# A change to a kernel

A Trainium2 kernel in raw Bass. Each change is traced through the code before it is run; then its result is given, and at the end why.

## The inputs

From the reference program:

~~~python
kernel_name = 'mk_adj_preln_d2_adj_r2_fb5e5c'
~~~

The reference program's inputs, by name, type and shape:

~~~text
x: float32 [128, 64, 256]
adj: float32 [64, 64]
L0_gnn_Wq: float32 [256, 256]
L0_gnn_Wk: float32 [256, 256]
L0_gnn_Wv: float32 [256, 256]
L1_gnn_w3_w: float32 [256, 512]
L1_gnn_w3_b: float32 [256]
L1_gnn_u3_w: float32 [256, 256]
L1_gnn_u3_b: float32 [256]
L1_gnn_w4_w: float32 [256, 512]
L1_gnn_w4_b: float32 [256]
L1_gnn_w5_w: float32 [256, 512]
L1_gnn_w5_b: float32 [256]
L1_gnn_u5_w: float32 [256, 256]
L1_gnn_u5_b: float32 [256]
~~~

## The kernel

This version passes the check below. Parts that the changes do not touch are left out, as marked.

~~~python
import concourse.bass as bass
from concourse import mybir
from contextlib import ExitStack
def gated_graph_kernel(nc, x, adj, adj_t, wq, wk, wv_t, w3_t, b3, u3_t, bu3, w4_t, b4, w5_t, b5,
                       u5_t, bu5, out):
    f32 = mybir.dt.float32
    f32r = mybir.dt.float32r
    ALU = mybir.AluOpType
    ACT = mybir.ActivationFunctionType
    P = 128
    B, N, D = x.shape
    C = D // P
    Q = 4
    T = Q * P
    G = B * N // T
    PAIRS = G // 2
    EPS = 1e-5
    K = 32
# ... lines 19 to 27 stand in the diff
        return TOK_START.index(name) if name in TOK_START else FEA_START.index(name)
    def use_in_round(name, i):
        if name in TOK_ROUND:
            return i * len(TOK_ROUND) + (len(TOK_START) + TOK_ROUND.index(name))
        return i * len(FEA_ROUND) + (len(FEA_START) + FEA_ROUND.index(name))
    def use_in_end(name):
        if name == "final 0":
            return len(TOK_START) + (PAIRS - 1) * len(TOK_ROUND)
        return len(FEA_START) + (PAIRS - 1) * len(FEA_ROUND) + FEA_END.index(name)
    ctx = ExitStack()
    with ctx:
        def sb(name, shape, dt=f32):
# ... lines 40 to 46 stand in the diff
        mask = sb("mask", [P, Q, P])
        ident = sb("ident", [P, P])
        ones = sb("ones", [P, 1])
# ... lines 50 to 55 left out
        x_s = [sb(f"x_s{s}", [P, Q, D]) for s in range(2)]
        resid = [sb(f"resid{s}", [P, Q, D]) for s in range(2)]
        h0 = [sb(f"h0{s}", [P, Q, D]) for s in range(2)]
# ... lines 59 to 61 left out
        h_hi = [sb(f"h_hi{s}", [P, C, T], f32r) for s in range(2)]
        h_lo = [sb(f"h_lo{s}", [P, C, T], f32r) for s in range(2)]
# ... lines 64 to 76 left out
        hx = sb("hx", [P, Q, D])
        hx_back = sb("hx_back", [P, BL, Q, C, K])
        hxT = sb("hxT", [P, C, T])
        hxT_hi = sb("hxT_hi", [P, C, T], f32r)
        hxT_lo = sb("hxT_lo", [P, C, T], f32r)
        q_s = sb("q_s", [P, C, T])
        v_hi = sb("v_hi", [P, Q, D], f32r)
        v_lo = sb("v_lo", [P, Q, D], f32r)
        S = sb("S", [P, Q, P])
        S_hi = sb("S_hi", [P, Q, P], f32r)
        S_lo = sb("S_lo", [P, Q, P], f32r)
# ... lines 88 to 96 left out
        raw = {"w3": r_s, "w4": z_s, "w5": c_s}
# ... lines 98 to 100 left out
        sum4 = o_s[0][:, 2:4, :].rearrange("p a b -> p (a b)")
        sumz = o_s[1][:, 0:2, :].rearrange("p a b -> p (a b)")
        sum5 = o_s[1][:, 2:4, :].rearrange("p a b -> p (a b)")
        gate = ctx.enter_context(nc.psum_tensor("gate", [P, C, T], f32))
        cand = ctx.enter_context(nc.psum_tensor("cand", [P, C, T], f32))
        tok = ctx.enter_context(nc.psum_tensor("tok", [P, Q, D], f32))
        fea = ctx.enter_context(nc.psum_tensor("fea", [P, C, T], f32))
        tokT = tok[:].rearrange("p (c a) d -> p c (a d)", c=C)
        feaS = fea[:, 0, :].rearrange("p (q n) -> p q n", n=P)
        HQ = Q // 2
        hx_trip = nc.dram_tensor("hx_trip", (2, P, Q * D), f32, kind="Internal").ap()
        h0_trip = nc.dram_tensor("h0_trip", (2, P, Q * D), f32, kind="Internal").ap()
        h_trip = nc.dram_tensor("h_trip", (P, Q * D), f32, kind="Internal").ap()
# ... lines 114 to 120 stand in the diff
        sum3_ready = sem("sum3_ready")
        m_full, w_sum, w_hi_ready, w_lo_ready, bias_ready = (
            sem("m_full"), sem("w_sum"), sem("w_hi_ready"), sem("w_lo_ready"), sem("bias_ready"))
        tok_full, fea_full, fea_taken = sem("tok_full"), sem("fea_full"), sem("fea_taken")
        tok_taken = sem("tok_taken")
        h_is_turned, h_out, h_in, t_ready = sem("h_is_turned"), sem("h_out"), sem("h_in"), sem("t_ready")
        final_ready = sem("final_ready")
        norm_full, norm_taken = sem("norm_full"), sem("norm_taken")
        r_full, z_full, c_full = sem("r_full"), sem("z_full"), sem("c_full")
        r_ready, z_ready, c_ready = sem("r_ready"), sem("z_ready"), sem("c_ready")
        rh_ready, rh_hi_ready, rh_lo_ready = sem("rh_ready"), sem("rh_hi_ready"), sem("rh_lo_ready")
        diff_ready, prod_ready, upd_ready = sem("diff_ready"), sem("prod_ready"), sem("upd_ready")
        h_hi_ready, a_hi_ready = sem("h_hi_ready"), sem("a_hi_ready")
        h_lo_ready = sem("h_lo_ready")
        h_new_ready = sem("h_new_ready")
# ... lines 136 to 141 left out
        hx_ready, h0_ready = sem("hx_ready"), sem("h0_ready")
        hxT_hi_ready, v_hi_ready = sem("hxT_hi_ready"), sem("v_hi_ready")
        hx_out, hx_in, hxT_turned, hxT_lo_ready = sem("hx_out"), sem("hx_in"), sem("hxT_turned"), sem("hxT_lo_ready")
        hxT_copied = sem("hxT_copied")
        h0_out, h0_in, h_lo_new = sem("h0_out"), sem("h0_in"), sem("h_lo_new")
        h0_plain = sem("h0_plain")
        S_hi_ready, S_lo_ready = sem("S_hi_ready"), sem("S_lo_ready")
# ... lines 149 to 152 left out
        def graph_pair(q):
            return slice(q * P, (q + 1) * P)
# ... lines 155 to 157 left out
        def _(sp):
            def load_x(g, s):
                sp.dma_start(x_s[s][:], x_g[g]).then_inc(x_in[s], 16)
# ... lines 161 to 172 left out
            def turn_h0(g, s):
                sp.wait_ge(h0_ready, Q * (g + 1))
                sp.dma_start(h0_trip[s], h0_blk[:].rearrange("p q d -> p (q d)")).then_inc(h0_out, 16)
                sp.wait_ge(h0_out, 16 * (g - 1))
                blocks_back(h0_back, h0_trip[s], h0_in)
            def turn_state(w, final_of=None):
                sp.wait_ge(h_is_turned, 2 * w)
                sp.dma_start(h_trip, h_turned[:].rearrange("p a q c f -> p (a q c f)")).then_inc(h_out, 16)
                if final_of is not None:
                    sp.wait_ge(final_ready, final_of + 1)
                sp.wait_ge(h_out, 16 * w + 16)
                blocks_back(h_back, h_trip, h_in)
# ... lines 185 to 210 stand in the diff
                turn_state(6 * i + 1)
                sp.wait_ge(resid_ready, 2 * i + 2)
                load_x(2 * i + 3, 1)
# ... lines 214 to 240 left out
        def _(pool):
# ... lines 242 to 252 left out
            def inverse_norm(taken, count):
                pool.wait_ge(taken, count)
                nc.gpsimd.tensor_tensor(rnorm[:], norm2[:], minus_half[:], ALU.pow).then_inc(rnorm_ready, 1)
            def h0_in_order(g, s):
# ... lines 257 to 259 left out
                for q in range(Q):
                    last = nc.gpsimd.tensor_copy(h0[s][:, q, :].rearrange("p (c b f) -> p c b f", c=C, b=BL),
                                                 h0_b[:, :, :, :, q])
                last.then_inc(h0_plain, 1)
            def keep_resid(g, s, final_of=None):
                pool.wait_ge(h0_ready, Q * (g + 1))
                if final_of is not None:
                    pool.wait_ge(final_ready, final_of + 1)
                pool.wait_ge(fence_done[2], g)
                nc.gpsimd.tensor_tensor(fence[:, 2:3], ones[:], ones[:], ALU.mult).then_inc(fence_done[2], 1)
                nc.gpsimd.tensor_copy(resid[s][:], x_s[s][:]).then_inc(resid_ready, 1)
# ... lines 271 to 291 stand in the diff
                keep_resid(2 * i + 2, 0, 2 * i)
                pool.wait_ge(h_is_turned, 12 * i + 14)
                keep_resid(2 * i + 3, 1, 2 * i + 1)
        @block.tensor
        def _(pe):
            def product(dst, lhs, rhs, start, stop):
                (l_hi, l_lo), (r_hi, r_lo) = lhs, rhs
                nc.tensor.matmul(dst, l_hi, r_hi, start=start, stop=False, skip_group_check=True)
                nc.tensor.matmul(dst, l_hi, r_lo, start=False, stop=False, skip_group_check=True)
                return nc.tensor.matmul(dst, l_lo, r_hi, start=False, stop=stop, skip_group_check=True)
            def weight(n, c, o):
                return W_hi[n][:, c, o * P:(o + 1) * P], W_lo[n][:, c, o * P:(o + 1) * P]
            def linear(dst, n, o, hi, lo, start, stop):
                for c in range(C):
                    last = product(dst, weight(n, c, o), (hi[:, c, :], lo[:, c, :]),
                                   start and c == 0, stop and c == C - 1)
                return last
            def tok_wait(n, b):
                if isinstance(n, int) and n == 0:
                    return
                pe.wait_ge(tok_taken, 2 * n + (b - 1))
            def tok_done(n):
                pe.wait_ge(tok_taken, 2 * n + 2)
            def fea_wait(n, b):
# ... lines 316 to 339 stand in the diff
                            last = product(tok[:, q, :], (hxT_hi[:, c, graph_pair(q)], hxT_lo[:, c, graph_pair(q)]),
                                           (W_hi["v"][:, c, :], W_lo["v"][:, c, :]), c == 0, c == C - 1)
                    last.then_inc(tok_full, 1)
            def scores(n, n_q):
                pe.wait_ge(fea_taken, 2 * n_q + 2)
                fea_wait(n, 0)
                fea_wait(n, 1)
                for q in range(Q):
                    for c in range(C):
                        last = nc.tensor.matmul(feaS[:, q, :], hxT[:, c, graph_pair(q)], q_s[:, c, graph_pair(q)],
                                                start=c == 0, stop=c == C - 1)
                last.then_inc(fea_full, 2)
            def norm_products(dst):
                for b in range(HQ):
                    two = sq[:, 2 * b:2 * b + 2, :].rearrange("p q n -> p (q n)")
                    last = nc.tensor.matmul(dst[:, 2 * b:2 * b + 2], two, of_half[:], start=True, stop=True)
                return last
            def norms_start(g, n_fea):
                pe.wait_ge(sq_ready, g + 1)
                fea_wait(n_fea, 1)
                last = norm_products(fea[:, 1, 0:Q])
# ... lines 361 to 369 stand in the diff
                pe.wait_ge(v_hi_ready, 2 * g + 2)
                tok_done(n_v)
                for b in range(2):
                    tok_wait(n_tok, b)
                    for q in range(HQ * b, HQ * b + HQ):
                        last = product(tok[:, q, :], (S_hi[:, q, :], S_lo[:, q, :]),
                                       (v_hi[:, q, :], v_lo[:, q, :]), True, True)
                    last.then_inc(tok_full, 1)
            def transpose_state(w, o, n):
                pe.wait_ge(upd_ready, 2 * w)
                for b in range(2):
                    tok_wait(n, b)
                    for q in range(HQ * b, HQ * b + HQ):
                        for c in range(C):
                            last = nc.tensor.transpose(tok[:, q, c * P:(c + 1) * P], h[o][:, c, graph_pair(q)], ident[:])
                    last.then_inc(tok_full, 1)
            def adjacency(c, src, n):
                fea_wait(n, c)
                for q in range(Q):
# ... lines 389 to 406 stand in the diff
                    for o in range(C):
                        last = product(gate[:, o, :], weight("w4", c, o), (a_hi[s][:, c, :], a_lo[s][:, c, :]),
                                       False, c == C - 1)
                        if c == C - 1:
# ... lines 411 to 423 stand in the diff
                    if o == 1 and norm is not None:
                        pe.wait_ge(norm_taken, norm)
                    linear(cand[:, o, :], "w5", o, a_hi[s], a_lo[s], True, False)
            def candidate_rh(w, s):
                if isinstance(w, int) and w == 0:
                    pe.wait_ge(w_lo_ready, len(names))
                pe.wait_ge(rh_hi_ready, 2 * w + 2)
                pe.wait_ge(rh_lo_ready, 2 * w + 2)
                for o in range(C):
                    linear(cand[:, o, :], "u5", o, rh_hi, rh_lo, False, True).then_inc(c_full, 1)
            def window(i, k, use, attention=True, new=True):
# ... lines 435 to 437 left out
                elif attention and k == 5:
                    weighted_sum(2 * i + 3, use("sum Y"), use("v Y"))
                if k == 0:
                    pe.wait_ge(h_lo_new, 4 * i + 2)
                elif k == 1:
# ... lines 443 to 450 stand in the diff
                    values(2 * i + 2, use("v X"))
                    scores(use("rel X"), use("q X"))
                elif attention and k == 4:
# ... lines 454 to 470 left out
                if attention and k == 2:
                    norms(2 * i + 2, w)
                elif attention and k == 4:
                    norms(2 * i + 3, w)
# ... lines 475 to 514 stand in the diff
                for k in (1, 2, 3, 4, 5):
                    window(i, k, lambda name: use_in_round(name, i))
                window(i + 1, 0, lambda name: use_in_round(name, i))
# ... lines 518 to 522 left out
        def _(act):
            def copy(dst, src):
                return nc.scalar.activation(dst, src, ACT.Copy)
            def tok_wait(n, b):
# ... lines 527 to 534 stand in the diff
                dst, done = (hx, hx_ready) if n == 0 else (h0[s], h0_ready)
                dst_b = hx_b if n == 0 else h0_b
                for q in range(Q):
                    out, src = dst[:, q, :], x_s[s][:, q, :]
                    if in_blocks:
                        out = dst_b[:, :, :, :, q]
# ... lines 541 to 562 stand in the diff
            def split_state(w, o):
                for c in range(C):
                    act.wait_ge(upd_ready, 2 * w + (c - 1))
                    copy(h_hi[o][:, c, :], h[o][:, c, :]).then_inc(h_hi_ready, 1)
            def take_back(w):
                act.wait_ge(h_in, 16 * BL * w)
                for c in range(C):
                    copy(t_s[:, :, c * P:(c + 1) * P].rearrange("p q (b f) -> p q b f", b=BL),
                         h_back[:, :, :, c, :].rearrange("p b q f -> p q b f")).then_inc(t_ready, 1)
# ... lines 572 to 581 stand in the diff
                    copy(h_hi[s][:, c, :], h[s][:, c, :]).then_inc(h_hi_ready, 1)
            def reset_sigmoid(w):
                for c in range(C):
# ... lines 585 to 598 left out
            def candidate_tanh(w):
                for c in range(C):
                    act.wait_ge(c_full, 2 * w + (c + 1))
                    nc.scalar.activation(c_s[:, c, :], cand[:, c, :], ACT.Tanh,
                                         bias=b_c[:, c:c + 1]).then_inc(c_ready, 1)
            def window(i, k, use, attention=True, new=True):
# ... lines 605 to 628 left out
                else:
                    update_sigmoid(w)
                    if k in (1, 2, 4):
# ... lines 632 to 641 stand in the diff
                    split_a(o, 1, use("adj %d" % k))
            n = use_in_start
# ... lines 644 to 679 stand in the diff
                window(i + 1, 0, lambda name: use_in_round(name, i))
            for k in (1, 2, 3, 4):
                window(PAIRS - 1, k, use_in_end, attention=False)
            window(PAIRS - 1, 5, use_in_end, attention=False, new=False)
        @block.vector
        def _(dve):
            def sub(dst, a, b):
                return nc.vector.tensor_tensor(dst, a, b, ALU.subtract)
            def tok_wait(n, b):
                dve.wait_ge(tok_full, 2 * n + (b + 1))
            def fea_wait(n, b):
                dve.wait_ge(fea_full, 2 * n + (b + 1))
            def split_weight(n, name, src):
                dve.wait_ge(w_hi_ready, n)
                sub(W_lo[name][:].rearrange("p c n -> p (c n)"), src,
                    W_hi[name][:].rearrange("p c n -> p (c n)")).then_inc(w_lo_ready, 1)
            def statistics(n, g, s, at):
                if n == 0:
# ... lines 698 to 705 stand in the diff
                for q in range(Q):
                    nc.vector.bn_aggr(mv[n][:, q, :], bn[n][:, q, :]).then_inc(mv_ready[n], 1)
                dve.wait_ge(mv_ready[n], Q * (g + 1))
                nc.vector.tensor_scalar(vare[n][:], mv[n][:, :, 1], EPS, None, ALU.add).then_inc(vare_ready[n], 1)
            def shifts(n, g):
# ... lines 711 to 722 stand in the diff
                dve.wait_ge(hx_in, 16 * BL * (g - 1))
                for c in range(C):
                    turn(hxT, hx_back[:, :, :, c, :], c).then_inc(hxT_turned, 1)
            def split_hx(g):
# ... lines 727 to 738 stand in the diff
                    sub(v_lo[:, part, :], tok[:, part, :], v_hi[:, part, :]).then_inc(tok_taken, 1)
            def mask_scores(n):
                fea_wait(n, 1)
                nc.vector.tensor_tensor(S[:], feaS, mask[:], ALU.mult).then_inc(fea_taken, 2)
            def split_S(g):
                dve.wait_ge(S_hi_ready, g + 1)
                sub(S_lo[:], S[:], S_hi[:]).then_inc(S_lo_ready, 1)
            def norms_by_token(src):
                for e in range(2):
                    for a in range(2):
                        last = nc.vector.tensor_copy(norm2[half(e), :].rearrange("p (b a) -> p b a", a=2)[:, :, a],
                                                     src[half(a), :].rearrange("p (b e) -> p b e", e=2)[:, :, e])
                return last
            def take_norm_start(n):
                fea_wait(n, 1)
                norms_by_token(fea[:, 1, 0:Q]).then_inc(fea_taken, 2)
            def take_norm(count):
                dve.wait_ge(norm_full, count)
                norms_by_token(cand[:, 1, 0:Q]).then_inc(norm_taken, 1)
# ... lines 758 to 765 left out
            def split_state(w, o):
                for c in range(C):
                    dve.wait_ge(h_hi_ready, 2 * w + (c + 3))
                    sub(h_lo[o][:, c, :], h[o][:, c, :], h_hi[o][:, c, :]).then_inc(h_lo_ready, 1)
            def split_a(v, s, c):
                dve.wait_ge(a_hi_ready, 2 * v + (c + 1))
                sub(a_lo[s][:, c, :], fea[:, c, :], a_hi[s][:, c, :]).then_inc(fea_taken, 1)
            def turn_h0(g, s):
                dve.wait_ge(h0_in, 16 * BL * (g - 1))
                for c in range(C):
                    turn(h[s], h0_back[:, :, :, c, :], c).then_inc(h_new_ready, 1)
            def split_new(v, s):
# ... lines 778 to 788 stand in the diff
                for b in range(2):
                    part = slice(HQ * b, HQ * b + HQ)
                    tok_wait(n, b)
                    nc.vector.tensor_tensor(o_s[s][:, part, :], tok[:, part, :], resid[s][:, part, :],
                                            ALU.add).then_inc(tok_taken, 1)
# ... lines 794 to 830 left out
            def split_rh(w):
                for c in range(C):
                    dve.wait_ge(rh_hi_ready, 2 * w + (c + 1))
                    sub(rh_lo[:, c, :], rh[:, c, :], rh_hi[:, c, :]).then_inc(rh_lo_ready, 1)
            def window(i, k, use, attention=True, new=True):
# ... lines 836 to 844 stand in the diff
                    dve.wait_ge(h_new_ready, 4 * i + 4)
                    reset_state(w, s)
                    if attention:
# ... lines 848 to 907 left out
                else:
                    final(2 * i - 2, 0, w - 1, i - 1)
                    dve.wait_ge(h_new_ready, 4 * i + 2)
# ... lines 911 to 916 left out
            n = use_in_start
            dve.sem_inc(h_lo_new, 4)
# ... lines 919 to 973 stand in the diff
                    window(i, k, lambda name: use_in_round(name, i))
                window(i + 1, 0, lambda name: use_in_round(name, i))
# ... lines 976 to 1005 left out
~~~

## The check

Each version is built for the chip and then run in the instruction-level simulator with its race detector on. The run must end, and the outputs must be finite and agree with the reference within bounds. A version can fail by a data race, a semaphore race, a deadlock, NaN or inf, wrong values, a read of memory that it has not written, or a refusal by the build. The simulator fills memory that was never written with NaN and refuses most reads of bytes that still belong to an earlier tile.

## Change 1, to the kernel above

~~~diff
--- before.py
+++ after.py
@@ -19,9 +19,9 @@
     BL = P // K
     x_g = x.rearrange("b n d -> (b n) d").rearrange("(g q p) d -> g p q d", q=Q, p=P)
     out_g = out.rearrange("b n d -> (b n) d").rearrange("(g q p) d -> g p q d", q=Q, p=P)
-    TOK_START = ["split x 0", "v 0", "split x 1", "sum 0", "v 1", "new first", "sum 1", "new 0"]
+    TOK_START = ["split x 0", "v 0", "sum 0", "v 1", "sum 1", "new 0"]
     TOK_ROUND = ["v X", "sum X", "v Y", "sum Y"]
-    FEA_START = ["q 0", "rel 0", "norm 0", "q 1", "rel 1", "adj first", "norm 1", "adj 0"]
+    FEA_START = ["q 0", "rel 0", "norm 0", "q 1", "rel 1", "adj first", "adj 0"]
     FEA_ROUND = ["adj 1", "q X", "rel X", "adj 2", "adj 3", "q Y", "rel Y", "adj 4", "adj 5", "adj 0"]
     FEA_END = ["adj 1", "adj 2", "adj 3", "adj 4"]
     def use_in_start(name):
@@ -40,7 +40,7 @@
             return ctx.enter_context(nc.sbuf_tensor(name, shape, dt))
         def sem(name):
             return ctx.enter_context(nc.semaphore(name))
-        names = ("m", "v", "u3", "w4", "wz", "w5", "u5")
+        names = ("m", "v", "u3", "w4", "w5", "wz", "u5")
         W_hi = {n: sb(f"W_hi_{n}", [P, C, D], f32r) for n in names}
         W_lo = {n: sb(f"W_lo_{n}", [P, C, D], f32r) for n in names}
         adjT = sb("adjT", [P, P])
@@ -114,7 +114,10 @@
         def blocks(t):
             return t[:].rearrange("p q d -> p (q d)").rearrange("p (b q c f) -> p c b f q", b=BL, q=Q, c=C)
         hx_b, h0_b = blocks(hx), blocks(h0_blk)
-        attn_w_in, adj_in, gate_w_in, bias_in = sem("attn_w_in"), sem("adj_in"), sem("gate_w_in"), sem("bias_in")
+        x_first = [sem("x_first0"), sem("x_first1")]
+        qk_in, v_w_in, mask_in, adj_in, bias_in = sem("qk_in"), sem("v_w_in"), sem("mask_in"), sem("adj_in"), sem("bias_in")
+        gate_w_in = {n: sem(f"{n}_in") for n in ("w4", "u3", "w5", "w3", "u5")}
+        m_hi_ready, turned_full, turned_taken = sem("m_hi_ready"), sem("turned_full"), sem("turned_taken")
         x_in = [sem("x_in0"), sem("x_in1")]
         stored = [sem("stored0"), sem("stored1")]
         const_zero, const_ready = sem("const_zero"), sem("const_ready")
@@ -185,26 +188,36 @@
             for s in range(2):
                 sp.sem_inc(stored[s], 16)
             sp.sem_inc(h_out, 16)
-            load_x(0, 0)
+            sp.sem_inc(x_in[0], 16)
+            for b in range(2):
+                part = slice(HQ * b, HQ * b + HQ)
+                sp.dma_start(x_s[0][:, part, :], x_g[0][:, part, :]).then_inc(x_first[b], 16)
             sp.dma_start(raw["q"].rearrange("p (c n) -> p c n", c=C),
-                         wq.rearrange("(c p) n -> p c n", p=P)).then_inc(attn_w_in, 16)
+                         wq.rearrange("(c p) n -> p c n", p=P)).then_inc(qk_in, 16)
             sp.dma_start(raw["k"].rearrange("p (c n) -> p c n", c=C),
-                         wk.rearrange("(c p) n -> p c n", p=P)).then_inc(attn_w_in, 16)
+                         wk.rearrange("(c p) n -> p c n", p=P)).then_inc(qk_in, 16)
+            load_x(1, 1)
             sp.dma_start(raw["v"].rearrange("p (c n) -> p c n", c=C),
-                         wv_t.rearrange("(c p) n -> p c n", p=P)).then_inc(attn_w_in, 16)
-            load_x(1, 1)
+                         wv_t.rearrange("(c p) n -> p c n", p=P)).then_inc(v_w_in, 16)
+            def load_w(name, src):
+                sp.dma_start(raw[name][:].rearrange("p a (c n) -> p (a c) n", n=D),
+                             src.rearrange("(c p) n -> p c n", p=P)).then_inc(gate_w_in[name], 16)
+            def load_u(name, src):
+                sp.dma_start(raw[name].rearrange("p (c n) -> p c n", c=C),
+                             src.rearrange("(c p) n -> p c n", p=P)).then_inc(gate_w_in[name], 16)
+            load_w("w4", w4_t)
+            load_u("u3", u3_t)
             sp.wait_ge(const_zero, 1)
             for e in range(2):
                 part = slice(e * N, (e + 1) * N)
+                for q in range(Q):
+                    sp.dma_start(mask[part, q, part], adj).then_inc(mask_in, 16)
+            load_w("w5", w5_t)
+            load_w("w3", w3_t)
+            for e in range(2):
+                part = slice(e * N, (e + 1) * N)
                 sp.dma_start(adjT[part, part], adj_t).then_inc(adj_in, 16)
-                for q in range(Q):
-                    sp.dma_start(mask[part, q, part], adj).then_inc(adj_in, 16)
-            for name, src in (("w4", w4_t), ("w3", w3_t), ("w5", w5_t)):
-                sp.dma_start(raw[name][:].rearrange("p a (c n) -> p (a c) n", n=D),
-                             src.rearrange("(c p) n -> p c n", p=P)).then_inc(gate_w_in, 16)
-            for name, src in (("u3", u3_t), ("u5", u5_t)):
-                sp.dma_start(raw[name].rearrange("p (c n) -> p c n", c=C),
-                             src.rearrange("(c p) n -> p c n", p=P)).then_inc(gate_w_in, 16)
+            load_u("u5", u5_t)
             for n, src in enumerate((b3, bu3, b4, b5, bu5)):
                 sp.dma_start(b_in[:, n, :], src).then_inc(bias_in, 16)
             def round_of(i, more=True):
@@ -271,21 +284,22 @@
             nc.gpsimd.tensor_tensor(fence[:, 4:5], ones[:], ones[:], ALU.mult).then_inc(fence_done[3], 1)
             n = use_in_start
             inverse_std(0, 0)
+            pool.wait_ge(hx_ready, Q)
             inverse_std(0, 1)
             inverse_norm(fea_taken, 2 * n("norm 0") + 2)
             inverse_std(1, 0)
-            inverse_norm(fea_taken, 2 * n("norm 1") + 2)
+            inverse_norm(norm_taken, 1)
             keep_resid(0, 0)
             inverse_std(1, 1)
             keep_resid(1, 1)
             with pool.Fori(0, PAIRS - 1) as i:
                 inverse_std(0, 2 * i + 2)
                 inverse_std(0, 2 * i + 3)
-                inverse_norm(norm_taken, 2 * i + 1)
+                inverse_norm(norm_taken, 2 * i + 2)
                 inverse_std(1, 2 * i + 2)
                 pool.wait_ge(h_is_turned, 12 * i + 8)
                 h0_in_order(2 * i + 2, 0)
-                inverse_norm(norm_taken, 2 * i + 2)
+                inverse_norm(norm_taken, 2 * i + 3)
                 inverse_std(1, 2 * i + 3)
                 pool.wait_ge(h_is_turned, 12 * i + 12)
                 h0_in_order(2 * i + 3, 1)
@@ -316,24 +330,36 @@
                 if isinstance(n, int) and n == 0:
                     return
                 pe.wait_ge(fea_taken, 2 * n + (b - 1))
-            def transpose_hx(g, n):
-                pe.wait_ge(hx_ready, Q * (g + 1))
-                for c in range(C):
-                    tok_wait(n, c)
-                    for q in range(Q):
-                        last = nc.tensor.transpose(tokT[:, c, graph_pair(q)], hx[:, q, c * P:(c + 1) * P], ident[:])
-                    last.then_inc(tok_full, 1)
-            def queries(g, n, n_hx=None):
+            def transpose_hx(g, dst, full):
+                for q in range(Q):
+                    pe.wait_ge(hx_ready, Q * g + q + 1)
+                    for c in range(C):
+                        last = nc.tensor.transpose(dst[:, c, graph_pair(q)], hx[:, q, c * P:(c + 1) * P], ident[:])
+                        if q == Q - 1:
+                            last.then_inc(full, 1)
+            def queries_start(g, n, lo_ready):
+                for o in range(C):
+                    fea_wait(n, o)
+                    for c in range(C):
+                        pe.wait_ge(hxT_hi_ready, 2 * g + (c + 1))
+                        nc.tensor.matmul(fea[:, o, :], weight("m", c, o)[0], hxT_hi[:, c, :], start=c == 0, stop=False,
+                                         skip_group_check=True)
+                    for c in range(C):
+                        nc.tensor.matmul(fea[:, o, :], weight("m", c, o)[1], hxT_hi[:, c, :], start=False, stop=False,
+                                         skip_group_check=True)
+                    for c in range(C):
+                        pe.wait_ge(lo_ready, c + 1)
+                        last = nc.tensor.matmul(fea[:, o, :], weight("m", c, o)[0], hxT_lo[:, c, :], start=False,
+                                                stop=c == C - 1, skip_group_check=True)
+                    last.then_inc(fea_full, 1)
+            def queries(g, n):
                 pe.wait_ge(hxT_hi_ready, 2 * g + 2)
-                if n_hx is not None:
-                    tok_done(n_hx)
-                else:
-                    pe.wait_ge(hxT_lo_ready, 2 * g - 2)
+                pe.wait_ge(hxT_lo_ready, 2 * g - 2)
                 for c in range(C):
                     fea_wait(n, c)
                     linear(fea[:, c, :], "m", c, hxT_hi, hxT_lo, True, True).then_inc(fea_full, 1)
-            def values(g, n):
-                for b in range(2):
+            def values(g, n, halves=(0, 1)):
+                for b in halves:
                     tok_wait(n, b)
                     for q in range(HQ * b, HQ * b + HQ):
                         for c in range(C):
@@ -361,9 +387,22 @@
                 last.then_inc(fea_full, 2)
             def norms(g, w):
                 pe.wait_ge(sq_ready, g + 1)
-                pe.wait_ge(c_ready, 2 * w + 2)
+                if isinstance(w, int) and w == 0:
+                    pe.wait_ge(turned_taken, 4)
+                else:
+                    pe.wait_ge(c_ready, 2 * w + 2)
                 last = norm_products(cand[:, 1, 0:Q])
                 last.then_inc(norm_full, 1)
+            def weighted_sum_start(g, n_tok):
+                pe.wait_ge(S_hi_ready, g + 1)
+                pe.wait_ge(S_lo_ready, g + 1)
+                for b in range(2):
+                    pe.wait_ge(v_hi_ready, 2 * g + (b + 1))
+                    tok_wait(n_tok, b)
+                    for q in range(HQ * b, HQ * b + HQ):
+                        last = product(tok[:, q, :], (S_hi[:, q, :], S_lo[:, q, :]),
+                                       (v_hi[:, q, :], v_lo[:, q, :]), True, True)
+                    last.then_inc(tok_full, 1)
             def weighted_sum(g, n_tok, n_v):
                 pe.wait_ge(S_hi_ready, g + 1)
                 pe.wait_ge(S_lo_ready, g + 1)
@@ -389,18 +428,26 @@
                     last = nc.tensor.matmul(fea[:, c, graph_pair(q)], src[:, q, c * P:(c + 1) * P], adjT[:],
                                             start=True, stop=True)
                 last.then_inc(fea_full, 1)
-            def transpose_new(g, s, n):
-                for c in range(C):
-                    tok_wait(n, c)
-                    for q in range(Q):
-                        last = nc.tensor.transpose(tokT[:, c, graph_pair(q)], h0[s][:, q, c * P:(c + 1) * P], ident[:])
-                    last.then_inc(tok_full, 1)
-            def reset_gate(w, s, n_a):
+            def transpose_new(g, s, dst, full):
+                for q in range(Q):
+                    pe.wait_ge(h0_ready, Q * g + q + 1)
+                    for c in range(C):
+                        last = nc.tensor.transpose(dst[:, c, graph_pair(q)], h0[s][:, q, c * P:(c + 1) * P], ident[:])
+                        if q == Q - 1:
+                            last.then_inc(full, 1)
+            def reset_gate_h_start():
+                pe.wait_ge(h_hi_ready, 2)
+                pe.wait_ge(w_lo_ready, 3)
+                for o in range(C):
+                    for c in range(C):
+                        pe.wait_ge(turned_taken, c + 3)
+                        product(gate[:, o, :], weight("u3", c, o), (h_hi[0][:, c, :], h_lo[0][:, c, :]), c == 0, False)
+            def reset_gate_h(w, s):
                 pe.wait_ge(h_hi_ready, 2 * w + 2)
                 for o in range(C):
-                    if not (isinstance(w, int) and w == 0):
-                        pe.wait_ge(z_ready, 2 * w + (o - 1))
+                    pe.wait_ge(z_ready, 2 * w + (o - 1))
                     linear(gate[:, o, :], "u3", o, h_hi[s], h_lo[s], True, False)
+            def reset_gate_a(w, s, n_a):
                 for c in range(C):
                     pe.wait_ge(a_hi_ready, 2 * w + (c + 1))
                     pe.wait_ge(fea_taken, 2 * n_a + (c + 1))
@@ -411,13 +458,13 @@
                             last.then_inc(r_full, 1)
             def update_gate(w, s):
                 if isinstance(w, int) and w == 0:
-                    pe.wait_ge(w_lo_ready, 5)
+                    pe.wait_ge(w_lo_ready, 6)
                 for o in range(C):
                     pe.wait_ge(r_ready, 2 * w + (o + 1))
                     linear(gate[:, o, :], "wz", o, a_hi[s], a_lo[s], False, True).then_inc(z_full, 1)
             def candidate_a(w, s, norm=None):
                 if isinstance(w, int) and w == 0:
-                    pe.wait_ge(w_lo_ready, 6)
+                    pe.wait_ge(w_lo_ready, 5)
                 for o in range(C):
                     if not (isinstance(w, int) and w == 0):
                         pe.wait_ge(c_ready, 2 * w + (o - 1))
@@ -443,8 +490,9 @@
                     pe.wait_ge(h_lo_new, 4 * i + 4)
                 else:
                     pe.wait_ge(h_lo_ready, 8 * i + 2 * (k - 1))
-                reset_gate(w, s, use("adj %d" % (k - 1)) if k > 1 else use_in_round("adj 0" if k else "adj 5", i - 1))
-                candidate_a(w, s, 2 * i + (k - 1) // 2 if attention and k in (3, 5) else None)
+                reset_gate_h(w, s)
+                reset_gate_a(w, s, use("adj %d" % (k - 1)) if k > 1 else use_in_round("adj 0" if k else "adj 5", i - 1))
+                candidate_a(w, s, 2 * i + (k + 1) // 2 if attention and k in (3, 5) else None)
                 update_gate(w, s)
                 if attention and k == 2:
                     queries(2 * i + 2, use("q X"))
@@ -475,40 +523,43 @@
             pe.wait_ge(const_ready, 1)
             for _ in range(16):
                 nc.tensor.matmul(cand[:, 0, 0:P], ident[:], ident[:], start=True, stop=True)
-            pe.wait_ge(attn_w_in, 48)
+            pe.wait_ge(qk_in, 32)
             for c in range(C):
                 for e in range(C):
                     last = nc.tensor.matmul(gate[:, 0, c * D:(c + 1) * D], raw["q"][:, e * D + c * P:e * D + (c + 1) * P],
                                             raw["k"][:, e * D:(e + 1) * D], start=e == 0, stop=e == C - 1)
             last.then_inc(m_full, 1)
             n = use_in_start
-            transpose_hx(0, n("split x 0"))
+            transpose_hx(0, tokT, tok_full)
             pe.wait_ge(w_lo_ready, 1)
-            queries(0, n("q 0"), n("split x 0"))
+            queries_start(0, n("q 0"), tok_taken)
             pe.wait_ge(w_lo_ready, 2)
-            values(0, n("v 0"))
+            pe.wait_ge(hxT_copied, 2)
+            values(0, n("v 0"), (0,))
             scores(n("rel 0"), n("q 0"))
-            transpose_hx(1, n("split x 1"))
+            values(0, n("v 0"), (1,))
             norms_start(0, n("norm 0"))
-            weighted_sum(0, n("sum 0"), n("v 0"))
-            queries(1, n("q 1"), n("split x 1"))
+            transpose_hx(1, cand, turned_full)
+            weighted_sum_start(0, n("sum 0"))
+            queries_start(1, n("q 1"), turned_taken)
             values(1, n("v 1"))
+            pe.wait_ge(hxT_copied, 4)
             scores(n("rel 1"), n("q 1"))
-            pe.wait_ge(h0_ready, Q)
-            transpose_new(0, 0, n("new first"))
+            transpose_new(0, 0, cand, turned_full)
+            pe.wait_ge(adj_in, 32)
             adjacency(0, h0[0], n("adj first"))
             adjacency(1, h0[0], n("adj first"))
+            reset_gate_h_start()
+            norms(1, 0)
+            weighted_sum_start(1, n("sum 1"))
             pe.wait_ge(w_lo_ready, 4)
-            norms_start(1, n("norm 1"))
-            weighted_sum(1, n("sum 1"), n("v 1"))
-            tok_done(n("new first"))
-            reset_gate(0, 0, n("adj first"))
+            reset_gate_a(0, 0, n("adj first"))
+            candidate_a(0, 0, 1)
             update_gate(0, 0)
-            candidate_a(0, 0)
-            pe.wait_ge(h0_ready, 2 * Q)
-            transpose_new(1, 1, n("new 0"))
+            tok_done(n("sum 1"))
+            transpose_new(1, 1, tokT, tok_full)
+            candidate_rh(0, 0)
             adjacency(0, h0[1], n("adj 0"))
-            candidate_rh(0, 0)
             adjacency(1, h0[1], n("adj 0"))
             tok_done(n("new 0"))
             with pe.Fori(0, PAIRS - 1) as i:
@@ -527,8 +578,8 @@
                 act.wait_ge(tok_full, 2 * n + (b + 1))
             def fea_wait(n, b):
                 act.wait_ge(fea_full, 2 * n + (b + 1))
-            def split_weight(n, name, src):
-                act.wait_ge(w_sum, n)
+            def split_weight(done, n, name, src):
+                act.wait_ge(done, n)
                 copy(W_hi[name][:].rearrange("p c n -> p (c n)"), src).then_inc(w_hi_ready, 1)
             def normalise(n, g, s, in_blocks=False):
                 act.wait_ge(shift_ready[n], g + 1)
@@ -541,22 +592,25 @@
                         src = src.rearrange("p (c b f) -> p c b f", c=C, b=BL)
                     nc.scalar.activation(out, src, ACT.Relu, bias=shift[n][:, q:q + 1],
                                          scale=rstd[n][:, q:q + 1]).then_inc(done, 1)
-            def split_hx_start(n):
-                for c in range(C):
-                    tok_wait(n, c)
-                    copy(hxT[:, c, :], tokT[:, c, :]).then_inc(hxT_copied, 1)
-                    copy(hxT_hi[:, c, :], tokT[:, c, :]).then_inc(hxT_hi_ready, 1)
+            def split_hx_start(src, full):
+                for c in range(C):
+                    act.wait_ge(full, c + 1)
+                    copy(hxT_hi[:, c, :], src[:, c, :]).then_inc(hxT_hi_ready, 1)
+                for c in range(C):
+                    copy(hxT[:, c, :], src[:, c, :]).then_inc(hxT_copied, 1)
             def split_hx(g):
                 for c in range(C):
                     act.wait_ge(hxT_turned, 2 * g + (c - 3))
                     copy(hxT_hi[:, c, :], hxT[:, c, :]).then_inc(hxT_hi_ready, 1)
-            def split_v(n):
-                for b in range(2):
+            def split_v(n, halves=(0, 1)):
+                for b in halves:
                     tok_wait(n, b)
                     copy(v_hi[:, HQ * b:HQ * b + HQ, :], tok[:, HQ * b:HQ * b + HQ, :]).then_inc(v_hi_ready, 1)
-            def split_S(n):
+            def round_S(n):
                 act.wait_ge(fea_taken, 2 * n + 2)
                 copy(S_hi[:], S[:]).then_inc(S_hi_ready, 1)
+            def square_S(n):
+                act.wait_ge(fea_taken, 2 * n + 2)
                 for e in range(2):
                     last = nc.scalar.activation(sq[half(e), :, :], S[half(e), :, half(e)], ACT.Square)
                 last.then_inc(sq_ready, 1)
@@ -572,10 +626,10 @@
             def split_a(s, c, n):
                 fea_wait(n, c)
                 copy(a_hi[s][:, c, :], fea[:, c, :]).then_inc(a_hi_ready, 1)
-            def split_new_start(s, n):
-                for c in range(C):
-                    tok_wait(n, c)
-                    copy(h_hi[s][:, c, :], tokT[:, c, :]).then_inc(h_hi_ready, 1)
+            def split_new_start(s, src, full, count):
+                for c in range(C):
+                    act.wait_ge(full, count + (c + 1))
+                    copy(h_hi[s][:, c, :], src[:, c, :]).then_inc(h_hi_ready, 1)
             def split_new(g, s):
                 for c in range(C):
                     act.wait_ge(h_new_ready, 2 * g + (c + 1))
@@ -632,10 +686,12 @@
                         take_back(w)
                 if attention and k == 2:
                     split_v(use("v X"))
-                    split_S(use("rel X"))
+                    round_S(use("rel X"))
+                    square_S(use("rel X"))
                 elif attention and k == 4:
                     split_v(use("v Y"))
-                    split_S(use("rel Y"))
+                    round_S(use("rel Y"))
+                    square_S(use("rel Y"))
                 candidate_tanh(w)
                 if k != 5 or new:
                     split_a(o, 0, use("adj %d" % k))
@@ -644,36 +700,36 @@
             act.wait_ge(const_zero, 2)
             nc.scalar.activation(fence[:, 3:4], ones[:], ACT.Sigmoid)
             normalise(0, 0, 0)
-            act.wait_ge(m_full, 1)
-            split_weight(0, "m", gate[:, 0, :])
-            split_hx_start(n("split x 0"))
-            act.wait_ge(attn_w_in, 48)
-            split_weight(0, "v", raw["v"])
+            split_hx_start(tokT, tok_full)
+            split_weight(v_w_in, 16, "v", raw["v"])
             normalise(0, 1, 1)
-            split_v(n("v 0"))
-            split_S(n("rel 0"))
-            split_hx_start(n("split x 1"))
-            act.wait_ge(gate_w_in, 16 * 5)
-            split_weight(0, "u3", raw["u3"])
-            split_weight(1, "w4", sum4)
+            split_v(n("v 0"), (0,))
+            split_weight(gate_w_in["u3"], 16, "u3", raw["u3"])
+            split_weight(w_sum, 1, "w4", sum4)
+            square_S(n("rel 0"))
+            round_S(n("rel 0"))
+            split_v(n("v 0"), (1,))
+            split_hx_start(cand, turned_full)
+            split_weight(w_sum, 2, "w5", sum5)
+            split_v(n("v 1"), (0,))
             normalise(1, 0, 0)
-            split_v(n("v 1"))
-            split_new_start(0, n("new first"))
-            split_S(n("rel 1"))
+            split_new_start(0, cand, turned_full, 2)
+            split_v(n("v 1"), (1,))
+            square_S(n("rel 1"))
             split_a(0, 0, n("adj first"))
             split_a(0, 1, n("adj first"))
-            split_weight(2, "wz", sumz)
+            round_S(n("rel 1"))
+            split_weight(w_sum, 3, "wz", sumz)
+            split_weight(gate_w_in["u5"], 16, "u5", raw["u5"])
             act.wait_ge(bias_ready, 3)
-            split_weight(3, "w5", sum5)
-            split_weight(0, "u5", raw["u5"])
             reset_sigmoid(0)
             split_rh(0)
             normalise(1, 1, 1)
+            split_new_start(1, tokT, tok_full, 2 * n("new 0"))
             update_sigmoid(0)
-            split_new_start(1, n("new 0"))
+            candidate_tanh(0)
             split_a(1, 0, n("adj 0"))
             split_a(1, 1, n("adj 0"))
-            candidate_tanh(0)
             with act.Fori(0, PAIRS - 1) as i:
                 for k in (1, 2, 3, 4, 5):
                     window(i, k, lambda name: use_in_round(name, i))
@@ -698,8 +754,12 @@
                     dve.wait_ge(x_in[s], 16 * at)
                 else:
                     dve.wait_ge(tok_taken, 2 * at + 2)
-                for q in range(Q):
+                stats_part(n, s, range(Q))
+                stats_end(n, g)
+            def stats_part(n, s, quarters):
+                for q in quarters:
                     nc.vector.bn_stats(bn[n][:, q, :], x_s[s][:, q, :]).then_inc(bn_ready[n], 1)
+            def stats_end(n, g):
                 dve.wait_ge(bn_ready[n], Q * (g + 1))
                 dve.wait_ge(fence_done[n], g)
                 nc.vector.memset(fence[:, n:n + 1], 0.0).then_inc(fence_done[n], 1)
@@ -711,12 +771,11 @@
                 dve.wait_ge(rstd_ready[n], g + 1)
                 nc.vector.scalar_tensor_tensor(shift[n][:], mv[n][:, :, 0], -1.0, rstd[n][:],
                                                ALU.mult, ALU.mult).then_inc(shift_ready[n], 1)
-            def split_hx_start(g, n):
-                for c in range(C):
-                    tok_wait(n, c)
-                    dve.wait_ge(hxT_copied, 2 * g + (c + 1))
+            def split_hx_start(g, src, full, taken):
+                for c in range(C):
+                    dve.wait_ge(full, c + 1)
                     dve.wait_ge(hxT_hi_ready, 2 * g + (c + 1))
-                    sub(hxT_lo[:, c, :], tokT[:, c, :], hxT_hi[:, c, :]).then_inc(tok_taken, 1)
+                    sub(hxT_lo[:, c, :], src[:, c, :], hxT_hi[:, c, :]).then_inc(taken, 1)
             def turn(dst, back, c):
                 return nc.vector.transpose(dst[:, c, :].rearrange("p (q a t) -> p a q t", q=Q, a=BL), back)
             def turn_hx(g):
@@ -727,12 +786,12 @@
                 for c in range(C):
                     dve.wait_ge(hxT_hi_ready, 2 * g + (c + 1))
                     sub(hxT_lo[:, c, :], hxT[:, c, :], hxT_hi[:, c, :]).then_inc(hxT_lo_ready, 1)
-            def take_q(n):
-                for c in range(C):
+            def take_q(n, parts=(0, 1)):
+                for c in parts:
                     fea_wait(n, c)
                     nc.vector.tensor_copy(q_s[:, c, :], fea[:, c, :]).then_inc(fea_taken, 1)
-            def split_v(g, n):
-                for b in range(2):
+            def split_v(g, n, halves=(0, 1)):
+                for b in halves:
                     part = slice(HQ * b, HQ * b + HQ)
                     tok_wait(n, b)
                     dve.wait_ge(v_hi_ready, 2 * g + (b + 1))
@@ -778,11 +837,12 @@
                 for c in range(C):
                     dve.wait_ge(h_hi_ready, 2 * v + (c + 1))
                     sub(h_lo[s][:, c, :], h[s][:, c, :], h_hi[s][:, c, :]).then_inc(h_lo_new, 1)
-            def take_new_start(v, s, n):
-                for c in range(C):
+            def take_new_start(v, s, src, full, count, taken):
+                for c in range(C):
+                    dve.wait_ge(full, count + (c + 1))
+                    nc.vector.tensor_copy(h[s][:, c, :], src[:, c, :]).then_inc(h_new_ready, 1)
                     dve.wait_ge(h_hi_ready, 2 * v + (c + 1))
-                    nc.vector.tensor_copy(h[s][:, c, :], tokT[:, c, :]).then_inc(h_new_ready, 1)
-                    sub(h_lo[s][:, c, :], tokT[:, c, :], h_hi[s][:, c, :]).then_inc(tok_taken, 1)
+                    sub(h_lo[s][:, c, :], src[:, c, :], h_hi[s][:, c, :]).then_inc(taken, 1)
             def add_resid(g, s, n, stores):
                 dve.wait_ge(resid_ready, g + 1)
                 dve.wait_ge(stored[s], stores * 16 + 16)
@@ -836,9 +896,9 @@
                 w, s, o = 6 * i + k, k % 2, 1 - k % 2
                 update(w, o, s)
                 if attention and k == 3:
-                    take_norm(2 * i + 1)
+                    take_norm(2 * i + 2)
                 elif attention and k == 5:
-                    take_norm(2 * i + 2)
+                    take_norm(2 * i + 3)
                 if k == 1:
                     if attention:
                         statistics(0, 2 * i + 2, 0, i + 2)
@@ -919,55 +979,69 @@
             for e in range(2):
                 for a in range(2):
                     nc.vector.memset(of_half[half(a), e:e + 1], 1.0 if a == e else 0.0)
-            statistics(0, 0, 0, 1)
+            for b in range(2):
+                dve.wait_ge(x_first[b], 16)
+                stats_part(0, 0, range(HQ * b, HQ * b + HQ))
+            stats_end(0, 0)
             shifts(0, 0)
+            dve.wait_ge(x_in[1], 16)
+            stats_part(0, 1, range(HQ))
             dve.wait_ge(m_full, 1)
-            split_weight(1, "m", gate[:, 0, :])
-            split_hx_start(0, n("split x 0"))
-            split_weight(2, "v", raw["v"])
-            statistics(0, 1, 1, 1)
+            nc.vector.tensor_copy(W_hi["m"][:].rearrange("p c n -> p (c n)"), gate[:, 0, :]).then_inc(m_hi_ready, 1)
+            dve.wait_ge(m_hi_ready, 1)
+            sub(W_lo["m"][:].rearrange("p c n -> p (c n)"), gate[:, 0, :],
+                W_hi["m"][:].rearrange("p c n -> p (c n)")).then_inc(w_lo_ready, 1)
+            stats_part(0, 1, range(HQ, Q))
+            split_hx_start(0, tokT, tok_full, tok_taken)
+            stats_end(0, 1)
+            take_q(n("q 0"), (0,))
+            split_weight(1, "v", raw["v"])
             shifts(0, 1)
-            take_q(n("q 0"))
-            split_v(0, n("v 0"))
-            dve.wait_ge(adj_in, 16 * 2 * (1 + Q))
+            take_q(n("q 0"), (1,))
+            dve.wait_ge(gate_w_in["w4"], 16)
+            nc.vector.tensor_tensor(sum4, raw["w4"][:, 0, :], raw["w4"][:, 1, :], ALU.add).then_inc(w_sum, 1)
+            split_v(0, n("v 0"), (0,))
+            split_weight(2, "u3", raw["u3"])
+            dve.wait_ge(mask_in, 16 * 2 * Q)
             mask_scores(n("rel 0"))
+            split_weight(3, "w4", sum4)
+            take_norm_start(n("norm 0"))
             split_S(0)
-            split_hx_start(1, n("split x 1"))
-            take_norm_start(n("norm 0"))
-            dve.wait_ge(gate_w_in, 16 * 5)
-            nc.vector.tensor_tensor(sum4, raw["w4"][:, 0, :], raw["w4"][:, 1, :], ALU.add).then_inc(w_sum, 1)
+            split_v(0, n("v 0"), (1,))
+            split_hx_start(1, cand, turned_full, turned_taken)
+            dve.wait_ge(gate_w_in["w5"], 16)
+            nc.vector.tensor_tensor(sum5, raw["w5"][:, 0, :], raw["w5"][:, 1, :], ALU.add).then_inc(w_sum, 1)
             add_attention(0, 0, n("sum 0"))
             statistics(1, 0, 0, n("sum 0"))
-            split_weight(3, "u3", raw["u3"])
+            take_q(n("q 1"))
             shifts(1, 0)
-            take_q(n("q 1"))
-            split_weight(4, "w4", sum4)
+            split_v(1, n("v 1"), (0,))
+            dve.wait_ge(gate_w_in["w3"], 16)
             nc.vector.tensor_tensor(sumz, raw["w3"][:, 0, :], raw["w3"][:, 1, :], ALU.add).then_inc(sum3_ready, 1)
             dve.wait_ge(w_sum, 1)
             dve.wait_ge(sum3_ready, 1)
             sub(sumz, sumz, sum4).then_inc(w_sum, 1)
-            split_v(1, n("v 1"))
             mask_scores(n("rel 1"))
-            take_new_start(0, 0, n("new first"))
-            split_S(1)
+            take_new_start(0, 0, cand, turned_full, 2, turned_taken)
+            split_v(1, n("v 1"), (1,))
             split_a(0, 0, 0)
             split_a(0, 0, 1)
-            nc.vector.tensor_tensor(sum5, raw["w5"][:, 0, :], raw["w5"][:, 1, :], ALU.add).then_inc(w_sum, 1)
+            take_norm(1)
+            split_S(1)
+            split_weight(4, "w5", sum5)
             dve.wait_ge(bias_in, 16 * 5)
             for dst, (m1, m2) in ((b_r, (2, 1)), (b_z, (0, 1)), (b_c, (3, 4))):
                 nc.vector.tensor_tensor(dst[:], b_in[:, m1, :], b_in[:, m2, :], ALU.add).then_inc(bias_ready, 1)
             split_weight(5, "wz", sumz)
-            take_norm_start(n("norm 1"))
-            split_weight(6, "w5", sum5)
             add_attention(1, 1, n("sum 1"))
             statistics(1, 1, 1, n("sum 1"))
-            split_weight(7, "u5", raw["u5"])
+            split_weight(6, "u5", raw["u5"])
             dve.wait_ge(w_lo_ready, len(names))
             dve.wait_ge(h_new_ready, 2)
             reset_state(0, 0)
             shifts(1, 1)
             split_rh(0)
-            take_new_start(1, 1, n("new 0"))
+            take_new_start(1, 1, tokT, tok_full, 2 * n("new 0"), tok_taken)
             kept_part(0, 0)
             with dve.Fori(0, PAIRS - 1) as i:
                 for k in (1, 2, 3, 4, 5):
~~~

### Trace

1. Hunks in diff order.
 - Use lists: TOK_START has 6 entries, FEA_START 7. `names` swaps w5 and wz.
 - Semaphores: new x_first, qk_in, v_w_in, mask_in, one gate_w_in per weight, m_hi_ready, turned_full and turned_taken.
 - SP: x_s[0] is loaded in halves, `sem_inc(x_in[0], 16)` is added, and weight, mask and adjT loads are reordered.
 - Pool: a hx_ready wait is added; inverse_norm counts move to norm_taken 1, 2i+2, 2i+3.
 - PE: per-quarter transposes into tokT or cand, queries_start, values by halves, weighted_sum_start, reset_gate split in two, norms(1) in cand, new prologue order.
 - ACT: W_hi["m"] leaves ACT, copies are reordered, round_S and square_S are separated.
 - DVE: stats_part/stats_end, halves of take_q and split_v, new prologue order, take_norm counts +1.

2. Loads. Do the changed waits cover every DMA? x_first[0] and [1] get 16 each, and DVE waits each before its two quarters. x_in[0] starts at 16 by `sem_inc`; the loop wait `16 * at`, at = i+2, is 32 for i=0, needing the next load_x too. qk_in is 32 for two DMAs, mask_in 16·2·4 = 128 for eight, adj_in 32 for two. Each waited total is the full total, as the Trainium skill's DMA page requires (an intermediate value shows nothing landed). u3 and v are read by DVE only after w_hi_ready 2 and 1, which ACT raises after its own DMA waits. The places of raw["q"], "k", "v", "u3" and "u5" are in left-out lines, so aliasing there is undecided.

3. Weight counts. W_hi["m"] is now a DVE copy, then `wait_ge(m_hi_ready, 1)`, then the subtraction: the same-engine read-after-write has its semaphore. ACT raises w_hi_ready in order v1, u3 2, w4 3, w5 4, wz 5, u5 6; DVE's split_weight arguments are 1 to 6 in that order. w_lo_ready becomes m1, v2, u3 3, w4 4, w5 5, wz 6, u5 7. PE waits 3 for u3, 4 for w4, 5 for candidate_a, 6 for update_gate, 7 for u5. w_sum is 1 for sum4, 2 for sum5, 3 for sumz, matching ACT's waits.

4. tok uses: split 0, v0 1, sum0 2, v1 3, sum1 4, new 5. PE raises tok_full to 2, 4, 6, 8, 10, 12.
 - values(0) half 0 waits tok_taken ≥ 1 and hxT_copied 2. ACT's two rounded copies and two plain copies precede that count, so no ACT read of bank 0 remains.
 - Half 1 waits 2. weighted_sum_start(0) waits tok_taken 3 then 4 and v_hi_ready 1 then 2, which are the v_lo and v_hi halves read.
 - values(1) waits 5 and 6, from add_attention(0); its body is left out, but `statistics(1, 0, 0, n("sum 0"))` expects 6.
 - sum1 waits 7 and 8, tok_done 10, and the new transpose gives 11 and 12. take_new_start waits 10+1 and 10+2. Counts agree.

5. fea uses: q0 0, rel0 1, norm0 2, q1 3, rel1 4, adj first 5, adj0 6. fea_full goes 1, 2, 4, 6, 7, 8, 10, 11, 12, 13, 14. fea_taken goes 2 (q0), 4 (mask), 6 (norm), 8, 10, 12. norms_start(0) waits 4; Pool waits 6. queries_start(1) waits 5 and 6, adjacency first 9 and 10, reset_gate_a 11 and 12, adj0 11 and 12. In the loop, "adj 0" of round i-1 at i=0 is -10+7+9 = 6, the same use. First "v X" is use 6, after tok 5.

6. cand as a staging area. Can a second write meet a reader? hx(1) fills both banks: turned_full 1, 2. ACT copies hi and then plain to hxT_copied 4; DVE raises turned_taken to 2. PE waits turned_taken 2 inside queries_start(1) and hxT_copied 4 before scores, so transpose_new(0) into cand is clean. That gives turned_full 3, 4. Then reset_gate_h_start waits h_hi_ready 2 and turned_taken 3, 4, and norms(1, 0) waits turned_taken 4. candidate_a may start bank 0 at once; for o=1 it waits norm_taken 1. Every reader on ACT and DVE is behind one of those waits.

7. Overwritten SBUF. normalise(0,1,1) rewrites hx after ACT has met tok_full 2, so the first transposes have finished. hxT_hi, hxT and hxT_lo of graph 1 are written after turned_full 1; PE issued queries, both value halves and scores of graph 0 before it, and the Trainium skill's TensorE page says matmuls complete in program order. q_s is rewritten after fea_full 7, behind scores(0). v_hi and v_lo are rewritten after tok_full 7, behind sum 0. Square now precedes rounding of S, and split_S waits S_hi_ready, so mask_scores(1) follows both ACT reads. rstd[0] has the Pool wait hx_ready 4, also implied by DVE's split_hx_start before stats_end(0,1). rstd[1] is guarded by keep_resid's h0_ready 4.

8. Gate accumulation. Does splitting the reset gate lose a partial sum? `c == 0` starts each gate bank once, the second c and reset_gate_a use start False, and nothing else writes gate between. DVE's two reads of gate[:,0,:] ended before w_lo_ready 1. The partial sums survive, since norms and weighted sums go to other banks. In queries_start the three sweeps give hi·hi, lo·hi and hi·lo, with one start and one stop per bank: the same sum.

9. Deadlock. PE's values(0) needs v from DVE, placed after take_q part 0, which needs only queries o=0. DVE's split_v half 0 needs ACT after normalise(0,1), which needs shifts(0,1), already ahead on DVE. take_norm_start precedes split_S(0) on DVE; norms_start needs ACT square, ahead of round. take_norm(1) precedes split_S(1) on DVE; PE issues norms(1) before weighted_sum(1), and needs square_S, which ACT issues before its first split_a. transpose_new(1) needs normalise(1,1), behind split_rh on ACT and shifts(1,1) on DVE; rh needs u5, split earlier. candidate_rh follows the transposes and update_gate is already issued. ACT's tanh wait comes before split_a(1), and PE issues candidate_rh before adj0. No cycle.

10. Norm counts. The prologue now takes one through cand. Loop: take_norm(2i+2) at k=3, Pool 2i+2, PE candidate_a 2i+(3+1)//2 = 2i+2; at k=5 all are 2i+3. Last trip i=PAIRS-2 ends at 2·PAIRS-1 = G-1 on all three. norm2 is rewritten by take_norm(1) after add_attention(0), whose use of rnorm lies in left-out lines.

11. Weighing. No printed line yields a fault. The riskiest new access is the second filling of cand by transpose_new(0), closed by `pe.wait_ge(hxT_copied, 4)` with turned_taken 2 in queries_start. What remains is the unseen placement of the raw weights. The forecast is a pass.

Verdict before the run: it passes the check (chance of passing: 82 in 100).

### Result

The version failed with a data race.

~~~text
PsumBankConflict: PSUM bank conflict (core 0): DVE READ(tok) and the earlier Activation READ(tok) both use PSUM bank 4, partitions 0-31, and nothing orders them: the earlier instruction is Activation instruction #8 and engine DVE is only synchronized with Activation instructions through #6.
Prior Instruction I-2167 : ACT Activation out=[dt.float32@hxT_set:[[1024, 128], [1, 512]]] in=[dt.float32@tok_set:[[1024, 128], [1, 512]], 0, 1, 0] func=ActivationFunctionType.Copy  update:S[hxT_copied]++1
Current Instruction I-2814 : DVE TensorTensor wait:S[hxT_hi_ready]>=1 out=[dt.float32r@hxT_lo_set:[[1024, 128], [1, 512]]] in=[dt.float32@tok_set:[[1024, 128], [1, 512]], dt.float32r@hxT_hi_set:[[1024, 128], [1, 512]]] op=AluOpType.subtract  update:S[tok_taken]++1
~~~

## Trying a fix

The DVE subtraction reads bank 4 of `tok`, synchronized with Activation only through #6; Activation #8, a plain copy raising `hxT_copied`, reads it too. ACT's `split_hx_start` now rounds both banks, then copies both, so `hxT_hi_ready` 1 precedes bank 0's plain copy. The change set this off by dropping `dve.wait_ge(hxT_copied, 2 * g + (c + 1))`. Steps 4 and 6 weighed PE writes, not two readers. The wait must return: counts 1 and 2 for graph 0, 3 and 4 for graph 1 in `cand`. Restoring it keeps both roundings first. The same slip stands in `take_new_start`, whose `tensor_copy` waits only for `full` while ACT rounds that bank; its `h_hi_ready` wait must come first again.

~~~diff
--- before.py
+++ after.py
@@ -775,4 +775,5 @@
                 for c in range(C):
                     dve.wait_ge(full, c + 1)
+                    dve.wait_ge(hxT_copied, 2 * g + (c + 1))
                     dve.wait_ge(hxT_hi_ready, 2 * g + (c + 1))
                     sub(hxT_lo[:, c, :], src[:, c, :], hxT_hi[:, c, :]).then_inc(taken, 1)
@@ -841,6 +842,6 @@
                 for c in range(C):
                     dve.wait_ge(full, count + (c + 1))
+                    dve.wait_ge(h_hi_ready, 2 * v + (c + 1))
                     nc.vector.tensor_copy(h[s][:, c, :], src[:, c, :]).then_inc(h_new_ready, 1)
-                    dve.wait_ge(h_hi_ready, 2 * v + (c + 1))
                     sub(h_lo[s][:, c, :], src[:, c, :], h_hi[s][:, c, :]).then_inc(taken, 1)
             def add_resid(g, s, n, stores):
~~~

Each DVE read of a transposed bank now follows every ACT read of it, in `tok` and in `cand`. ACT's copies wait only for PE's `full` counts and ACT's own order, so the two waits close no cycle, and no semaphore total changes. What remains is the unseen placement of the raw weights, or another fault hidden behind this early one. A pass is the likelier outcome. Chance of passing: 80 in 100.

The patched version passed the check.

The run shows that the detector reports nothing with both waits in place; the version was not run on a chip. The restored `hxT_copied` wait cures the reported pair and keeps both roundings ahead of the plain copies. It gives up the overlap of the first `hxT_lo` subtraction with ACT's rounding of the second bank. No run tested the `take_new_start` hunk alone, so its need is read from the code, not proven.

## Why change 1 failed

The rule comes from the message and the Trainium skill's PSUM page: two engines may not touch one bank × quadrant at once, reads against reads included. Before the change ACT made each bank's plain and rounded copies together, and DVE waited for both counts. A chip is exposed too: that page measured ScalarE-read with VectorE-read raising `PSUM_COLLISION`, with mostly wrong data for colliding readers. Whether these two overlap in time was not run.

The trace in hindsight. The false sentence is step 11's "No printed line yields a fault". Step 6 holds for PE's writes but stops short. It asked only "Can a second write meet a reader?" and closed with "Every reader on ACT and DVE is behind one of those waits". Those are PE waits. They order the next PE write, and never one reader against the other reader of the same filling. Step 4 did the same for `tok` with "no ACT read of bank 0 remains": that too is true at that wait, but it tests only PE's next write.

Step 1 recorded reordered ACT copies but not the deleted DVE wait on `hxT_copied`. Setting ACT's new order beside DVE's remaining wait, with the PSUM page's read-read rule, shows the pair in `tokT` and again in `cand`.

Step 11 also misses `take_new_start`, where the diff shows `tensor_copy` moving ahead of the `h_hi_ready` wait.

To carry over. When a change reorders copies out of PSUM or drops or moves a wait between ACT and DVE, pair every read by one engine with every read by the other in the same bank × quadrant and name the semaphore that orders each pair. Waits on the PE side before the next write do not by themselves order two readers of the same filling.
